# A change to a kernel

A Trainium2 kernel in raw Bass. Each change is traced through the code before it is run; then its result is given, and at the end why.

## The inputs

The reference program's inputs, by name, type and shape:

~~~text
x: float32 [4, 512, 256]
ctx_1024: float32 [4, 512, 256]
g_xattn: float32 [2]
g_ffn: float32 [2]
L0_xattn_Wq: float32 [256, 256]
L0_xattn_bq: float32 [256]
L0_xattn_Wk: float32 [256, 256]
L0_xattn_bk: float32 [256]
L0_xattn_Wv: float32 [256, 256]
L0_xattn_bv: float32 [256]
L0_xattn_Wo: float32 [256, 256]
L0_xattn_bo: float32 [256]
L0_ffn_router_w: float32 [8, 256]
L0_ffn_router_b: float32 [8]
L0_ffn_expert_weights: float32 [8, 256, 256]
L1_xattn_Wq: float32 [256, 256]
L1_xattn_bq: float32 [256]
L1_xattn_Wk: float32 [256, 256]
L1_xattn_bk: float32 [256]
L1_xattn_Wv: float32 [256, 256]
L1_xattn_bv: float32 [256]
L1_xattn_Wo: float32 [256, 256]
L1_xattn_bo: float32 [256]
L1_ffn_w1: float32 [1024, 256]
L1_ffn_w2: float32 [256, 1024]
~~~

## The kernel

This version passes the check below. Parts that the changes do not touch are left out, as marked.

~~~python
from contextlib import ExitStack
import concourse.bass as bass
from concourse import mybir
F32 = mybir.dt.float32
BF16 = mybir.dt.bfloat16
U32 = mybir.dt.uint32
ALU = mybir.AluOpType
ACT = mybir.ActivationFunctionType
AX = mybir.AxisListType
RADD = bass.bass_isa.ReduceOp.add
P = 128
B, S, D = 4, 512, 256
H, DH = 16, 16
L = 2
NP = L * B
NT = S // P
NC = D // P
NE = 8
HID = 4 * D
GH = 4
NG = H // GH
SLOTS = 6
KR = DH * SLOTS
MP = 3
LEAD = 6
RING = 4
LN_EPS = 1e-5
MOE_EPS = 1e-10
Q_EPS = 1e-5
MAGIC = 12582912.0
SCALE = DH ** -0.5
RT_BEFORE = (0, 3, 6, 10, 14, 19, 25)
RT_OPS = 30
class Count:
    def __init__(self):
        self.n, self.i, self.per = {}, None, {}
    def __call__(self, kind, mult=1, add=0):
        v = mult * self.n.get(kind, 0) + add
        d = mult * self.per.get(kind, 0)
        if self.i is None or d == 0:
            return max(v, 0) + 1
        assert v >= 0, (kind, v)
        return self.i * d + (v + 1)
    def index(self, kind, add=0):
        v, d = self.n.get(kind, 0) + add, self.per.get(kind, 0)
        return v if self.i is None or d == 0 else self.i * d + v
    def turn(self, kind):
        return self.n.get(kind, 0) % 2
    def add(self, kind, k=1):
        self.n[kind] = self.n.get(kind, 0) + k
def phase0_steps():
    out = [("LOAD0", ())]
    for l in range(L):
        for c in range(NC):
            out.append(("SPLIT", ("K", l, c, 2 * l + c)))
        if l == 0:
            out.append(("STATS", (0,)))
        for k in range(NT // 2):
            out.append(("VV", (l, k)))
        out.append(("VST", (l,)))
        if l == 0:
            out.append(("LN", (0,)))
    for c in range(NC):
        out.append(("XT", (c,)))
    for c in range(NC):
        out.append(("SPLIT", ("Q", 0, c, 4 + c)))
    return out
def post0_steps():
    at = [[] for _ in range(H * NT)]
    at[0] += [("XLOAD", (0,))]
    for c in range(NC):
        at[7 + c] += [("OT", (c,))]
        at[17 + c] += [("XT", (c,))]
        at[61] += [("XT", (c,))]
        at[62 + c] += [("SPLIT", ("Q", 1, c, 6 + c))]
    for k in range(NT // 2):
        at[10 + 2 * k] += [("OP", (0, k))]
    at[13] += [("STATS", (1,))]
    at[15] += [("LN", (1,))]
    at[20] += [("RT", ())]
    for k in range(len(RT_BEFORE)):
        at[21 + k] += [("RV", (k,))]
    for n in range(NT * NE // 2):
        at[28 + 2 * n] += [("ME", (n // (NE // 2), n % (NE // 2)))]
    at[58] += [("XSTORE", (0,)), ("STATS", (1,))]
    at[60] += [("LN", (1,))]
    return at
def post1_steps():
    at = [[] for _ in range(H * NT)]
# ... lines 90 to 104 left out
def period_steps(first, last, post):
    out = [("PERIOD", ())]
    for u in range(H):
        lead = not last or u + LEAD < H
        pv = u % GH == 0 and not (first and u == 0)
        for k in range(NT):
            out.append(("TILE", (u, k, lead, pv)))
            if u % GH == 0 and k == NT - 1:
                if pv:
                    out.append(("OE", ()))
                if u > 0 and not last:
                    out += [("RELOADQK", (u // GH - 1, 1)), ("RELOADV", (u // GH - 1, 1))]
                if u == 0 and not first:
                    out += [("RELOADQK", (NG - 1, 0)), ("RELOADV", (NG - 1, 0))]
            if u % GH == 1 and k == 1 and not (first and u == 1):
                out.append(("NT", ((u // GH - 1) % NG,)))
            if (u + LEAD) % GH == GH - 1 and lead and k == NT - 1:
                out.append(("M", ()))
            if (u + LEAD) % GH == 0 and k == 3 and (not last or u + LEAD <= H):
                out.append(("MT", (((u + LEAD) // GH - 1) % NG,)))
            if first and k == 0:
                out.append(("TERNARY", (u,)))
            out += post[u * NT + k] if post else []
    return out
def adds(kind, args):
    if kind == "TILE":
        return [("S", int(args[2])), ("T", 1), ("PV", GH * int(args[3]))]
    if kind == "LEAD":
        return [("S", 1)]
    if kind == "SPLIT":
        return [("SPLIT", 1), (f"P{args[3]}", 1)]
    if kind == "LASTPV":
        return [("PV", GH)]
    return [(kind, 1)]
def walk(steps, ops, n):
    for kind, args in steps:
        if kind in ops:
            ops[kind](*args)
        for k, v in adds(kind, args):
            n.add(k, v)
def loop(eng, times, steps, ops, n):
    n.per = {}
    for kind, args in steps:
        for k, v in adds(kind, args):
            n.per[k] = n.per.get(k, 0) + v
    with eng.Fori(0, times) as i:
        n.i = i
        walk(steps, ops, n)
    for k, v in n.per.items():
        n.add(k, v * (times - 1))
    n.i, n.per = None, {}
def program(eng, ops, n):
    ops.get("INIT", lambda: None)()
    walk(phase0_steps(), ops, n)
    walk([("RELOADQK", (g, 0)) for g in range(NG)], ops, n)
    ops.get("PREP", lambda: None)()
    loop(eng, B - 1, phase0_steps(), ops, n)
    ops.get("PHASE0_END", lambda: None)()
    walk([("RELOADV", (g, 0)) for g in range(NG)], ops, n)
    for u in range(LEAD):
        walk([("LEAD", (u, k)) for k in range(NT)], ops, n)
        walk([("M", ())] if u == GH - 1 else [("MT", (0,))] if u == GH else [], ops, n)
    walk(period_steps(True, False, None), ops, n)
    loop(eng, B - 1, period_steps(False, False, post0_steps()), ops, n)
    walk(period_steps(False, False, post0_steps()), ops, n)
    loop(eng, B - 2, period_steps(False, False, post1_steps()), ops, n)
    walk(period_steps(False, True, post1_steps()), ops, n)
    walk([("PERIOD", ())] + [("LASTPV", (k,)) for k in range(NT)] + [("OE", ()), ("NT", (NG - 1,))], ops, n)
    walk([s for steps in post1_steps() for s in steps], ops, n)
def build(nc, x, ctxT, g_xattn, g_ffn, Wq, bq, Wk, bk, Wv, bv, Wo, bo, rw, rb, ew, w1, w2, out):
    with ExitStack() as ctx:
        def sb(name, shape, dt=F32):
            return ctx.enter_context(nc.sbuf_tensor(name, shape, dt))
        def ps(name, shape, dt=F32):
            return ctx.enter_context(nc.psum_tensor(name, shape, dt))
        def sem(name):
            return ctx.enter_context(nc.semaphore(name))
        kd = nc.dram_tensor("kd", [NP, NC, P, SLOTS, S], BF16, kind="Internal").ap()
        qd = nc.dram_tensor("qd", [NP, NC, P, SLOTS, S], BF16, kind="Internal").ap()
        vd = nc.dram_tensor("vd", [NP, NT, P, H * 32], F32, kind="Internal").ap()
        x2d = nc.dram_tensor("x2d", [B, S, D], F32, kind="Internal").ap()
        wq = [sb(f"wq{l}", [P, NC, D]) for l in range(L)]
        wk = [sb(f"wk{l}", [P, NC, D]) for l in range(L)]
        wv = [sb(f"wv{l}", [P, NC, D]) for l in range(L)]
        wo = [sb(f"wo{l}", [P, NC, D]) for l in range(L)]
        bqc = sb("bqc", [P, L, NC])
        bkc = sb("bkc", [P, L, NC])
# ... lines 192 to 194 left out
        rbb = sb("rbb", [P, NE])
        moe = sb("moe", [P, NC, NE * D])
        w1q = sb("w1q", [P, NC, HID], BF16)
        w2q = sb("w2q", [P, HID // P, D], BF16)
# ... lines 199 to 219 left out
        on = sb("on", [P, NT, D])
# ... lines 221 to 238 left out
        hh = sb("hh", [P, NT, HID])
# ... lines 240 to 259 left out
        c_ffn = sem("c_ffn")
        c_late = sem("c_late")
        c_ks = sem("c_ks")
# ... lines 263 to 305 left out
        v_st = sem("v_st")
# ... lines 307 to 313 left out
        p_ln = sem("p_ln")
# ... lines 315 to 317 left out
        d_m = [sem(f"d_m{r}") for r in range(2)]
        dq = [sem(f"d_q{g}") for g in range(NG)]
        dk = [sem(f"d_k{g}") for g in range(NG)]
        dv = [sem(f"d_v_{g}") for g in range(NG)]
        def apart(eng, sm, v):
            if not isinstance(v, int):
                v = eng.to_reg(v)
                eng.wait_ge(c_pool, 1)
            return sm, v
        N_LATE = 4
        N_VEC = L + 4
        LN_OPS = NT
        ST_OPS = 2 * NT
        XQ_OPS = 11
        HQ_OPS = 6
        block = ctx.enter_context(nc.Block())
        @block.sync
        def _(sp):
            n = Count()
            def init():
                for one in (d_xin, d_xst, *d_p, *d_v, *d_m, *dq, *dk, *dv):
                    sp.sem_inc(one, 1)
                for w, d in ((wk, Wk), (wv, Wv), (wq, Wq)):
                    for l in range(L):
                        sp.dma_start(w[l][:], d[l].rearrange("(c p) o -> p c o", p=P)).then_inc(
                            c_wk if w is wk else c_load, 16)
                sp.wait_ge(d_ctx, 16)
                sp.wait_ge(d_x0, 16)
                for dst, src in ((hh[:, 0:2, :], w1.rearrange("(c p) o -> p c o", p=P)),
                                 (hh[:, 2:4, :].rearrange("p a (b o) -> p (a b) o", o=D),
                                  w2.rearrange("(c p) o -> p c o", p=P)),
                                 *((wo[l][:], Wo[l].rearrange("(c p) o -> p c o", p=P)) for l in range(L)),
                                 *((moe[:, c, :], ew[c * P:(c + 1) * P, :]) for c in range(NC))):
                    sp.dma_start(dst, src).then_inc(c_ffn if dst.tensor is hh[:].tensor else c_late, 16)
            def batch(l):
                return n.index("LOAD0", l * B - 1)
            def split(what, l, c, r):
                sp.wait_ge(*apart(sp, v_split, n("SPLIT", 3, 3)))
                if what == "K" or l == 0:
                    at = (kd if what == "K" else qd)[batch(l)]
                else:
                    at = qd[n.index("XLOAD", B - 1)]
                pr = pbuf[r]
                if what == "Q":
                    sp.dma_start(at[c, :, 0:3, :], pr[:, 0:3, :]).then_inc(d_p[r], 16)
                    sp.dma_start(at[c, :, 3:5, :], pr[:, 0:2, :]).then_inc(d_p[r], 16)
                    sp.dma_start(at[c, :, 5, :], pr[:, 0, :]).then_inc(d_p[r], 16)
                else:
                    sp.dma_start(at[c, :, 0:3, :], pr[:, 0:1, :].to_broadcast([P, 3, S])).then_inc(d_p[r], 16)
                    sp.dma_start(at[c, :, 3:5, :], pr[:, 1:2, :].to_broadcast([P, 2, S])).then_inc(d_p[r], 16)
                    sp.dma_start(at[c, :, 5, :], pr[:, 2, :]).then_inc(d_p[r], 16)
            def vstore(l):
                sp.wait_ge(*apart(sp, v_VV, n("VV")))
                sp.dma_start(vd[batch(l)].rearrange("k p f -> p k f"),
                             vst[l].rearrange("p k h f -> p k (h f)")).then_inc(d_v[l], 16)
            def reload_qk(g, ahead):
                for r in range(8):
                    sp.wait_ge(*apart(sp, d_p[r], n(f"P{r}", 48)))
                p = n.index("PERIOD", ahead - 1) if "PERIOD" in n.n else 0
                sp.wait_ge(*apart(sp, pe_t, n("T", 1, -NT)))
                c, r0 = g // 2, g % 2 * GH * DH
                for stack, dram, sm in ((qs, qd, dq), (ks, kd, dk)):
                    sp.dma_start(stack[0:KR, g * GH:(g + 1) * GH, :],
                                 dram[p, c, r0:r0 + GH * DH].rearrange("(h d) s t -> (d s) h t", h=GH)
                                 ).then_inc(sm[g], 16)
            def reload_v(g, ahead):
                for l in range(L):
                    sp.wait_ge(*apart(sp, d_v[l], n("VST", 8)))
                p = n.index("PERIOD", ahead - 1) if "PERIOD" in n.n else 0
                sp.wait_ge(*apart(sp, pe_pv, n("PV")))
                sp.dma_start(vg[:, :, g * GH:(g + 1) * GH, :].rearrange("p k h f -> p k (h f)"),
                             vd[p, :, :, g * GH * 32:(g + 1) * GH * 32].rearrange("k p f -> p k f")
                             ).then_inc(dv[g], 16)
            def max_rows(g):
                r = n.turn("MT")
                sp.wait_ge(*apart(sp, a_mt, n("MT", 1, 1)))
                for k in range(MP):
                    sp.dma_start(qs[KR + k:KR + k + 1, g * GH:(g + 1) * GH, :].rearrange("p h (t q) -> p (h t) q", q=P),
                                 mt[k * GH * NT:(k + 1) * GH * NT, r, :]).then_inc(d_m[r], 16)
            def xload(l):
                sp.wait_ge(*apart(sp, p_xb, n("XLOAD")))
                sp.wait_ge(v_ln, B * LN_OPS + 1)
                if l:
                    sp.wait_ge(d_xst, 16 * B + 1)
                b = n.index("XLOAD", -l * B)
                src = x if l == 0 else x2d
                sp.dma_start(xin[:], src[b].rearrange("(t p) d -> p t d", p=P)).then_inc(d_xin, 16)
            def xstore(l):
                b = n.index("XSTORE", -l * B)
                if l == 0:
                    sp.wait_ge(*apart(sp, v_ME, n("ME", 2)))
                    sp.dma_start(x2d[b].rearrange("(t p) d -> p t d", p=P), x1[:]).then_inc(d_xst, 16)
                else:
                    sp.wait_ge(*apart(sp, v_F2, n("F2")))
                    sp.dma_start(out[b].rearrange("(t p) d -> p t d", p=P), x1[:]).then_inc(d_xst, 16)
            program(sp, {"INIT": init, "SPLIT": split, "VST": vstore, "RELOADQK": reload_qk, "RELOADV": reload_v, "MT": max_rows,
                         "XLOAD": xload, "XSTORE": xstore}, n)
            sp.wait_ge(*apart(sp, d_xst, n("XSTORE", 16)))
            for r in range(8):
                sp.wait_ge(*apart(sp, d_p[r], n(f"P{r}", 48)))
            for l in range(L):
                sp.wait_ge(*apart(sp, d_v[l], n("VST", 8)))
        @block.gpsimd
        def _(pool):
            n = Count()
            g = nc.gpsimd
            def init():
                for one in (p_m, p_ln, p_xb):
                    pool.sem_inc(one, 1)
            def constants():
                for k, (dst, v) in enumerate(((identf[:], 0.0), (identb[:], 0.0), (halfs[:], -0.5), (mp[:], 0.0),
                                              (vst[0], 1.0), (vg[:], 1.0))):
                    g.memset(dst, v).then_inc(c_pool, 1)
                pool.wait_ge(c_pool, 6)
                g.iota(iota8[:], pattern=[[1, NE]], base=0, channel_multiplier=0,
                       allow_small_or_imprecise_dtypes=True).then_inc(c_pool, 1)
                pool.wait_ge(c_pool, 7)
                for m in (identf, identb):
                    g.affine_select(out=m[:], in_=m[:], compare_op=ALU.not_equal, fill=1.0, base=0,
                                    pattern=[[-1, P]], channel_multiplier=1).then_inc(c_pool, 1)
            def load0():
                b = n.index("LOAD0")
                pool.wait_ge(*apart(pool, v_ln, n("LN", LN_OPS)))
                pool.dma_start(xin[:], x[b].rearrange("(t p) d -> p t d", p=P)).then_inc(d_x0, 16)
                pool.wait_ge(*apart(pool, pe_VV, n("VV")))
                pool.dma_start(ctxb[:], ctxT[b].rearrange("(c p) t -> p c t", p=P)).then_inc(d_ctx, 16)
                if n.n.get("LOAD0", 0) == 0:
                    constants()
            def ln(src):
                pool.wait_ge(*apart(pool, v_st, n("STATS", ST_OPS, ST_OPS)))
                ve, r0, t0, r1 = (lnw[:, k, :] for k in range(4))
                steps = [lambda: g.tensor_scalar(ve, mv[:, :, 1], LN_EPS, None, ALU.add),
                         lambda: g.tensor_tensor(r0, ve, halfs[:], ALU.pow),
                         lambda: g.tensor_tensor(t0, r0, r0, ALU.mult),
                         lambda: g.tensor_tensor(t0, t0, ve, ALU.mult),
                         lambda: g.tensor_scalar(t0, t0, -0.5, 1.5, ALU.mult, ALU.add),
                         lambda: g.tensor_tensor(r1, r0, t0, ALU.mult)]
                for k, f in enumerate(steps):
                    f().then_inc(p_ln, 1)
                    pool.wait_ge(*apart(pool, p_ln, n("STATS", 6, k + 1)))
                if n.n.get("STATS", 0) == 0:
                    g.memset(ks[KR:KR + MP], -1.0).then_inc(c_ks, 1)
            def prep():
                pool.wait_ge(c_ks, 1)
                pool.wait_ge(c_wabs, 2)
                g.partition_all_reduce(wtot[:], wsum[:], P, RADD).then_inc(c_wsum, 1)
            def ternary(u):
                k, w = u // (H // 2), 2 * 2 * HID // H
                cols = slice(u % (H // 2) * w, u % (H // 2) * w + w)
                raw = hh[:, 2 * k:2 * k + 2, :].rearrange("p a b -> p (a b)")[:, cols]
                flat = (w1q, w2q)[k][:].rearrange("p a b -> p (a b)")[:, cols]
                pool.wait_ge(v_prep, 6)
                if u:
                    pool.wait_ge(c_ternary, 3 * u)
                g.tensor_scalar(flat, raw, wth[:, 2 + k:3 + k], None, ALU.is_lt).then_inc(c_ternary, 1)
                g.tensor_scalar(hr[:, 0:w], raw, wth[:, k:k + 1], None, ALU.is_gt).then_inc(c_ternary, 1)
                pool.wait_ge(c_ternary, 3 * u + 2)
                g.tensor_tensor(flat, hr[:, 0:w], flat, ALU.subtract).then_inc(c_ternary, 1)
            def m():
                r = n.turn("M")
                pool.wait_ge(*apart(pool, v_max, n("M", 4 * GH, 4 * GH)))
                pool.wait_ge(*apart(pool, pe_mt, n("M", 1, -1)))
                w = GH * NT
                p1, p2, p3 = (mp[:, r, k * w:(k + 1) * w] for k in range(MP))
                steps = [lambda: g.tensor_copy(p1, mx[:, r]),
                         lambda: g.tensor_tensor(mr[:, r], mx[:, r], p1, ALU.subtract),
                         lambda: g.tensor_copy(p2, mr[:, r]),
                         lambda: g.tensor_tensor(p3, mr[:, r], p2, ALU.subtract)]
                for k, f in enumerate(steps):
                    f().then_inc(p_m, 1)
                    pool.wait_ge(*apart(pool, p_m, n("M", 4, k + 1)))
            def xb(l):
                pool.wait_ge(*apart(pool, d_xin, n("XLOAD", 16, 16)))
                pool.wait_ge(c_prep, 2)
                pool.wait_ge(*apart(pool, d_xst, n("XSTORE", 16)))
                pool.wait_ge(*apart(pool, v_ln, n("LN", LN_OPS)))
                g.tensor_tensor(x1[:], xin[:], bob[:, l:l + 1, :].to_broadcast([P, NT, D]), ALU.add
                                ).then_inc(p_xb, 1)
            program(pool, {"INIT": init, "LOAD0": load0, "STATS": ln, "PREP": prep, "TERNARY": ternary, "M": m, "XLOAD": xb}, n)
        @block.tensor
        def _(pe):
            n = Count()
            mm = nc.tensor.matmul
            freed = {"VV": (v_VV, 1, 1), "SPLIT": (a_SPLIT, 2, 2), "XT": (a_XT, 1, 1), "OT": (a_OT, 1, 1),
                     "OP": (v_OP, 1, 1), "RT": (v_rt, RT_OPS, 1), "ME": (v_ME, 2, 2), "XB": (a_XB, 1, 1),
                     "F1": (a_F1, 1, 1), "HT": (a_HT, 1, 1), "F2": (v_F2, 1, 1)}
            use = {"k": 0, "banks": 6, "last": []}
            def reset():
                use["k"], use["last"] = 0, [None] * 2
            def bank(kind):
                b = use["k"] % use["banks"]
                if use["last"][b] is not None:
                    k, v = use["last"][b]
                    pe.wait_ge(freed[k][0], v)
                elif b == 0:
                    for k, (sm, per, _) in freed.items():
                        if n.n.get(k, 0) or n.per.get(k, 0):
                            pe.wait_ge(sm, n(k, per))
                use["last"][b] = (kind, n(kind, freed[kind][1], freed[kind][2]))
                use["k"] += 1
                return psX[:, b, :]
            def init():
                for one in (pe_s, pe_t, pe_pv, pe_mt, pe_nt, pe_SPLIT, pe_VV, pe_XT, pe_OT,
                            pe_OP, pe_RT, pe_ME, pe_XB, pe_F1, pe_HT, pe_F2):
                    pe.sem_inc(one, 1)
                pe.wait_ge(c_pool, 9)
                pe.wait_ge(c_wk, 16 * L)
            def load0():
                use["k"] = 0
                use["last"] = [(k, n(k, freed[k][1], -freed[k][1] * (1 - c))) for k in ("VV", "XT", "SPLIT")
                               for c in range(2)]
                pe.wait_ge(d_ctx, n("LOAD0", 16, 15))
            def split(what, l, c, r):
                o = bank("SPLIT")
                if what == "Q":
                    pe.wait_ge(a_XT, n("XT"))
                w, src = (wk[l], ctxb) if what == "K" else (wq[l], xnt)
                for k in range(NC):
                    i = mm(o, w[:, k, c * P:(c + 1) * P], src[:, k, :], start=k == 0, stop=k == NC - 1)
                i.then_inc(pe_SPLIT, 1)
            def vv(l, half):
                o = bank("VV")
                pe.wait_ge(c_load, 16 * 2 * L)
                for t in range(2):
                    for k in range(NC):
                        i = mm(o[:, t * D:(t + 1) * D], ctxb[:, k, (2 * half + t) * P:(2 * half + t + 1) * P],
                               wv[l][:, k, :], start=k == 0, stop=k == NC - 1)
                i.then_inc(pe_VV, 1)
            def xt(c):
                o = bank("XT")
                pe.wait_ge(v_ln, n("LN", LN_OPS))
                for t in range(NT):
                    i = nc.tensor.transpose(o[:, t * P:(t + 1) * P], xn[:, t, c * P:(c + 1) * P], identf[:])
                i.then_inc(pe_XT, 1)
            def s_tile(u, k, idx):
                h = u % H
                if k == 0 and h % GH == 0:
                    pe.wait_ge(dq[h // GH], idx)
                    pe.wait_ge(dk[h // GH], idx)
                pe.wait_ge(v_max, n("S", 1, -1))
                mm(psS[:, k % 2, :], qs[0:KR, h, k * P:(k + 1) * P], ks[0:KR, h, :], start=True, stop=True
                   ).then_inc(pe_s, 1)
            def t_tile(u, k):
                if k == 0 and u % GH == 0:
                    g = u // GH
                    r = g % 2
                    pe.wait_ge(d_m[r], n("PERIOD", 96, -96 + 48 * (g // 2 + 1)))
                pe.wait_ge(a_exp, n("T", 1, -1))
                mm(psT[:, k % 2, :], ks[0:KR + MP, u, k * P:(k + 1) * P], qs[0:KR + MP, u, :], start=True, stop=True
                   ).then_inc(pe_t, 1)
            def pv_tiles(u, k, back):
                g = (u // GH - 1) % NG
                if k == 0:
                    pe.wait_ge(dv[g], n("PERIOD", 16, -16 if g == NG - 1 else 0))
                    pe.wait_ge(a_oe, n("OE"))
                pe.wait_ge(a_exp, n("T", 1, -back))
                for j in range(GH):
                    mm(psO[32 * j:32 * j + 32, :], vg[:, k, g * GH + j, :], pt[:, j, k, :], start=k == 0,
                       stop=k == NT - 1, tile_position=(0, 32 * j)).then_inc(pe_pv, 1)
            def tile(u, k, lead, pv):
                if lead:
                    per = n("PERIOD", 16) if u + LEAD < H else n("PERIOD", 16, 16)
                    s_tile(u + LEAD, k, per)
                if pv:
                    pv_tiles(u, k, NT - 1)
                t_tile(u, k)
            def m_transpose(g):
                pe.wait_ge(a_mt, n("MT"))
                pe.wait_ge(v_norm, n("NT", 2))
                pe.wait_ge(p_m, n("MT", 4, 4))
                nc.tensor.transpose(psA[:, 0:P // 2].bitcast(BF16), mp[:, n.turn("MT"), :],
                                    identb[:]).then_inc(pe_mt, 1)
            def o_transpose(g):
                pe.wait_ge(a_oe, n("NT", 1, 1))
                pe.wait_ge(a_mt, n("MT"))
                pe.wait_ge(v_norm, n("NT", 2))
                r = n.turn("NT")
                for t in range(NT):
                    i = nc.tensor.transpose(psA[:, t * P:(t + 1) * P], osb[:, r, t * P:(t + 1) * P], identf[:])
                i.then_inc(pe_nt, 1)
            def ot(c):
                o = bank("OT")
                pe.wait_ge(v_norm, n("NT", 2))
                for t in range(NT):
                    i = nc.tensor.transpose(o[:, t * P:(t + 1) * P], on[:, t, c * P:(c + 1) * P], identf[:])
                i.then_inc(pe_OT, 1)
            def op(l, half):
                o = bank("OP")
                pe.wait_ge(a_OT, n("OT"))
                for t in range(2):
                    for k in range(NC):
                        tt = 2 * half + t
                        i = mm(o[:, t * D:(t + 1) * D], ont[:, k, tt * P:(tt + 1) * P], wo[l][:, k, :],
                               start=k == 0, stop=k == NC - 1)
                i.then_inc(pe_OP, 1)
            def router():
                o = bank("RT")
                pe.wait_ge(a_XT, n("XT"))
                for t in range(NT):
                    for k in range(NC):
                        i = mm(o[:, t * NE:(t + 1) * NE], xnt[:, k, t * P:(t + 1) * P], rwt[:, k, :],
                               start=k == 0, stop=k == NC - 1)
                i.then_inc(pe_RT, 1)
            def experts(t, e2):
                o = bank("ME")
                for k in range(NC):
                    i = mm(o, xnt[:, k, t * P:(t + 1) * P], moe[:, k, e2 * S:(e2 + 1) * S],
                           start=k == 0, stop=k == NC - 1)
                i.then_inc(pe_ME, 1)
            def xb():
                o = bank("XB").bitcast(BF16)
                pe.wait_ge(c_ternary, 3 * H)
                pe.wait_ge(v_xq, n("XQ", XQ_OPS))
                for c in range(NC):
                    for t in range(NT):
                        i = nc.tensor.transpose(o[:, c * S + t * P:c * S + (t + 1) * P], xi[:, t, c * P:(c + 1) * P],
                                                identb[:])
                i.then_inc(pe_XB, 1)
            def f1(t, half):
                o = bank("F1")
                pe.wait_ge(a_XB, n("XB"))
                for k in range(NC):
                    i = mm(o, xit[:, k, t * P:(t + 1) * P], w1q[:, k, half * S:(half + 1) * S],
                           start=k == 0, stop=k == NC - 1)
                i.then_inc(pe_F1, 1)
            def ht(t):
                o = bank("HT").bitcast(BF16)
                pe.wait_ge(v_hq, n("HT", HQ_OPS, HQ_OPS))
                for k in range(HID // P):
                    i = nc.tensor.transpose(o[:, k * P:(k + 1) * P], hq[:, t % 2, k * P:(k + 1) * P], identb[:])
                i.then_inc(pe_HT, 1)
            def f2(t):
                o = bank("F2")
                pe.wait_ge(a_HT, n("HT"))
                for k in range(HID // P):
                    i = mm(o[:, 0:D], hqt[:, t % 2, k, :], w2q[:, k, :], start=k == 0, stop=k == HID // P - 1)
                i.then_inc(pe_F2, 1)
            def phase0_end():
                pe.wait_ge(c_vec, 16 * N_VEC)
                pe.wait_ge(c_late, 16 * N_LATE)
                pe.wait_ge(c_ks, 1)
                use["banks"] = 2
                pe.wait_ge(a_SPLIT, n("SPLIT", 2))
                pe.wait_ge(a_XT, n("XT"))
                pe.wait_ge(v_VV, n("VV"))
            def lead(u, k):
                s_tile(u, k, 17)
            def last_pv(k):
                pv_tiles(H, k, NT - 1 - k)
            program(pe, {"INIT": init, "LOAD0": load0, "SPLIT": split, "VV": vv, "XT": xt, "PHASE0_END": phase0_end,
                         "LEAD": lead, "PERIOD": reset, "TILE": tile, "LASTPV": last_pv, "MT": m_transpose,
                         "NT": o_transpose, "OT": ot, "OP": op, "RT": router, "ME": experts, "XB": xb, "F1": f1,
                         "HT": ht, "F2": f2}, n)
        @block.scalar
        def _(act):
            n = Count()
            a = nc.scalar.activation
            use = {"k": 0, "banks": 6}
            def bank():
                b = use["k"] % use["banks"]
                use["k"] += 1
                return psX[:, b, :]
            def skip(*_):
                use["k"] += 1
            def reset():
                use["k"] = 0
            def init():
                for one in (a_exp, a_oe, a_mt, a_SPLIT, a_XT, a_OT, a_rexp, a_XB, a_F1, a_HT):
                    act.sem_inc(one, 1)
                def rows(v, w):
                    return v.rearrange("(a n) -> a n", a=1).to_broadcast([P, w])
# ... lines 689 to 698 left out
                act.wait_ge(c_bias, 16 * 3 * L)
            def split(what, l, c, b):
                o = bank()
                r = n.turn("SPLIT")
                bias = (bkc if what == "K" else bqc)[:, l, c:c + 1]
                act.wait_ge(pe_SPLIT, n("SPLIT", 1, 1))
                act.wait_ge(v_split, n("SPLIT", 3, -3))
                act.wait_ge(d_p[b], n(f"P{b}", 48))
                a(qf[:, r, :], o, ACT.Identity, bias=bias).then_inc(a_SPLIT, 1)
                a(pbuf[b][:, 0, :], o, ACT.Identity, bias=bias).then_inc(a_SPLIT, 1)
            def xt(c):
                o = bank()
                act.wait_ge(pe_XT, n("XT", 1, 1))
                act.wait_ge(pe_SPLIT, n("SPLIT"))
                act.wait_ge(pe_ME, n("ME"))
                act.wait_ge(pe_RT, n("RT"))
                a(xnt[:, c, :], o, ACT.Copy).then_inc(a_XT, 1)
            def ot(c):
                o = bank()
                act.wait_ge(pe_OT, n("OT", 1, 1))
                act.wait_ge(pe_OP, n("OP"))
                a(ont[:, c, :], o, ACT.Copy).then_inc(a_OT, 1)
            def tile(u, k, lead, pv):
                if pv:
                    act.wait_ge(pe_pv, n("PV", 1, GH))
                act.wait_ge(pe_t, n("T", 1, 1))
                a(pt[:, u % GH, k, :], psT[:, k % 2, :], ACT.Exp, scale=SCALE).then_inc(a_exp, 1)
            def oe():
                act.wait_ge(pe_pv, n("OE", 4 * GH, 4 * GH))
                act.wait_ge(pe_nt, n("OE", 1, -1))
                a(osb[:, n.turn("OE"), :], psO[:], ACT.Copy).then_inc(a_oe, 1)
            def mt_(g):
                r = n.turn("MT")
                act.wait_ge(pe_mt, n("MT", 1, 1))
                act.wait_ge(d_m[r], n("MT", 24, -24 * r))
                a(mt[:, r, :], psA[0:MP * GH * NT, 0:P // 2].bitcast(BF16), ACT.Copy).then_inc(a_mt, 1)
            def router(k):
                if k:
                    return
                act.wait_ge(v_rt, n("RT", RT_OPS, 3 - RT_OPS))
                a(rt[:, 2], rt[:, 1], ACT.Exp).then_inc(a_rexp, 1)
            def xb():
                o = bank().bitcast(BF16)
                act.wait_ge(pe_XB, n("XB", 1, 1))
                act.wait_ge(pe_F1, n("F1"))
                a(xit[:].rearrange("p c t -> p (c t)"), o, ACT.Copy).then_inc(a_XB, 1)
            def f1(t, half):
                o = bank()
                act.wait_ge(pe_F1, n("F1", 1, 1))
                act.wait_ge(v_hq, n("HQ", HQ_OPS))
                act.wait_ge(c_ternary, 3 * H)
                a(hh[:, t, half * S:(half + 1) * S], o, ACT.Gelu, scale=am[:, 2, t:t + 1]).then_inc(a_F1, 1)
            def ht(t):
                o = bank().bitcast(BF16)
                act.wait_ge(pe_HT, n("HT", 1, 1))
                act.wait_ge(pe_F2, n("HT", 1, -min(t, 1)))
                a(hqt[:, t % 2].rearrange("p k t -> p (k t)"), o, ACT.Copy).then_inc(a_HT, 1)
            def prep():
                act.wait_ge(c_vec, 16 * N_VEC)
                a(gt[:], gate[:], ACT.Tanh).then_inc(c_gate, 1)
                act.wait_ge(c_ffn, 16 * 2)
                for k in range(2):
                    if k:
                        act.wait_ge(c_wabs, 1)
                    a(hq[:].rearrange("p a b -> p (a b)"), hh[:, 2 * k:2 * k + 2, :].rearrange("p a b -> p (a b)"),
                      ACT.Abs, accum_out=wsum[:, k:k + 1]).then_inc(c_wabs, 1)
                act.wait_ge(c_wabs, 2)
            def phase0_end():
                use["banks"] = 2
                for r in range(6):
                    act.wait_ge(d_p[r], n(f"P{r}", 48))
                act.wait_ge(d_v[0], n("VST", 8))
            program(act, {"INIT": init, "LOAD0": reset, "SPLIT": split, "VV": skip, "XT": xt, "PREP": prep,
                          "PHASE0_END": phase0_end, "PERIOD": reset, "TILE": tile, "OE": oe, "MT": mt_, "OT": ot, "OP": skip, "RT": skip,
                          "RV": router,
                          "ME": skip, "XB": xb, "F1": f1, "HT": ht, "F2": skip}, n)
        @block.vector
        def _(dve):
            n = Count()
            v = nc.vector
            use = {"k": 0, "banks": 6}
            def bank():
                b = use["k"] % use["banks"]
                use["k"] += 1
                return psX[:, b, :]
            def skip(*_):
                use["k"] += 1
            def reset():
                use["k"] = 0
            def init():
                for one in (v_hr, v_prep, v_max, v_norm, v_split, v_VV, v_ln, v_st, v_OP, v_rt,
                            v_ME, v_xq, v_hq, v_F2):
                    dve.sem_inc(one, 1)
                dve.wait_ge(c_bias, 16 * 3 * L)
                dve.wait_ge(c_pool, 9)
            def stats(src):
                xs = x1 if src else xin
                dve.wait_ge(v_ln, n("LN", LN_OPS))
                if src:
                    dve.wait_ge(v_OP, n("OP"))
                    dve.wait_ge(v_ME, n("ME", 2))
                else:
                    dve.wait_ge(d_x0, n("STATS", 16, 15))
                for t in range(NT):
                    v.bn_stats(st[:, t, :], xs[:, t, :]).then_inc(v_st, 1)
                for t in range(NT):
                    dve.wait_ge(*apart(dve, v_st, n("STATS", ST_OPS, t + 1)))
                    v.bn_aggr(mv[:, t, :], st[:, t, :]).then_inc(v_st, 1)
            def ln(src):
                xs = x1 if src else xin
                dve.wait_ge(v_xq, n("XQ", XQ_OPS))
                dve.wait_ge(p_ln, n("LN", 6, 6))
                dve.wait_ge(pe_XT, n("XT"))
                for t in range(NT):
                    v.tensor_scalar(xn[:, t, :], xs[:, t, :], mv[:, t, 0:1], lnw[:, 3, t:t + 1], ALU.subtract,
                                    ALU.mult).then_inc(v_ln, 1)
            def split(what, l, c, b):
                skip()
                r = n.turn("SPLIT")
                dve.wait_ge(a_SPLIT, n("SPLIT", 2, 2))
                dve.wait_ge(v_split, n("SPLIT", 3))
                v.tensor_tensor(qt[:, r, :], qf[:, r, :], pbuf[b][:, 0, :], ALU.subtract).then_inc(v_split, 1)
                dve.wait_ge(v_split, n("SPLIT", 3, 1))
                v.tensor_copy(pbuf[b][:, 1, :], qt[:, r, :]).then_inc(v_split, 1)
                dve.wait_ge(v_split, n("SPLIT", 3, 2))
                v.tensor_tensor(pbuf[b][:, 2, :], qt[:, r, :], pbuf[b][:, 1, :], ALU.subtract).then_inc(v_split, 1)
            def vv(l, half):
                o = bank()
                dve.wait_ge(pe_VV, n("VV", 1, 1))
                dve.wait_ge(d_v[l], n("VST", 8, -8 * l))
                v.tensor_tensor(vst[l][:, 2 * half:2 * half + 2, :, 0:DH], o.rearrange("p (k h d) -> p k h d", k=2, d=DH),
                                bvb[:, l:l + 1, :].rearrange("p a (h d) -> p a h d", d=DH).to_broadcast([P, 2, H, DH]),
                                ALU.add).then_inc(v_VV, 1)
            def prep():
                dve.wait_ge(c_gate, 1)
                for l in range(L):
                    v.tensor_scalar(bob[:, l, :], bob[:, l, :], gt[:, l:l + 1], None, ALU.mult).then_inc(c_prep, 1)
                dve.wait_ge(c_wsum, 1)
                v.tensor_scalar(wmean[:], wtot[:], 1.0 / (D * HID), Q_EPS, ALU.mult, ALU.max).then_inc(v_prep, 1)
                dve.wait_ge(v_prep, 2)
                v.tensor_scalar(wth[:, 0:2], wmean[:], 0.5, None, ALU.mult).then_inc(v_prep, 1)
                v.tensor_scalar(wth[:, 2:4], wmean[:], -0.5, None, ALU.mult).then_inc(v_prep, 1)
                v.tensor_scalar(dqf[:, 0:1], wmean[:, 0:1], 1.0 / 127.0, None, ALU.mult).then_inc(v_prep, 1)
                v.tensor_scalar(dqf[:, 1:2], wmean[:, 1:2], gt[:, 3:4], 1.0 / 127.0, ALU.mult, ALU.mult).then_inc(v_prep, 1)
                dve.wait_ge(v_prep, 6)
            def phase0_end():
                use["banks"] = 2
            def maxima(u, k):
                w = GH * NT
                r, m = n.n.get("S", 0) // w % 2, n.n.get("S", 0) % w
                if m == 0:
                    dve.wait_ge(p_m, n("M", 4, -4))
                dve.wait_ge(pe_s, n("S", 1, 1))
                v.tensor_reduce(mx[:, r, m:m + 1], psS[:, k % 2, :], AX.X, ALU.max).then_inc(v_max, 1)
            def tile(u, k, lead, pv):
                if lead:
                    maxima(u, k)
            def norm(g):
                dve.wait_ge(pe_nt, n("NT", 1, 1))
                o = psA[:].rearrange("p (t j f) -> p t j f", j=GH, f=32)
                dve.wait_ge(v_norm, n("NT", 2))
                v.reciprocal(rinv[:], o[:, :, :, DH]).then_inc(v_norm, 1)
                dve.wait_ge(v_norm, n("NT", 2, 1))
                if g == 0:
                    dve.wait_ge(pe_OT, n("OT"))
                v.tensor_tensor(on[:, :, g * GH * DH:(g + 1) * GH * DH].rearrange("p t (j d) -> p t j d", d=DH),
                                o[:, :, :, 0:DH], rinv[:].unsqueeze(3).to_broadcast([P, NT, GH, DH]), ALU.mult
                                ).then_inc(v_norm, 1)
            def op(l, half):
                o = bank()
                dve.wait_ge(pe_OP, n("OP", 1, 1))
                dve.wait_ge(p_xb, n("XLOAD"))
                xs = x1[:, 2 * half:2 * half + 2, :].rearrange("p t d -> p (t d)")
                v.scalar_tensor_tensor(out=xs, in0=o, scalar=gt[:, l:l + 1], in1=xs, op0=ALU.mult, op1=ALU.add
                                       ).then_inc(v_OP, 1)
            def logits():
                use["logits"] = bank()
# ... lines 876 to 878 left out
                def link(ins, held=True):
                    count[0] += 1
                    ins.then_inc(v_rt, 1)
                    if held:
                        dve.wait_ge(v_rt, n("RT", RT_OPS, count[0] - RT_OPS))
                lg, cent, ex, pr, top, e1, e2 = (rt[:, k] for k in range(7))
                mxl, sm, rs, tw, wr, acc, ra, sc = (rsm[:, k] for k in range(8))
                def bc(m):
                    return m.unsqueeze(2).to_broadcast([P, NT, NE])
# ... lines 888 to 926 left out
            def experts(t, e2):
                o = bank()
                dve.wait_ge(pe_ME, n("ME", 1, 1))
                dve.wait_ge(v_ln, n("LN", LN_OPS))
                for k in range(2):
                    e = 2 * e2 + k
                    dve.wait_ge(v_ME, n("ME", 2, k))
                    v.scalar_tensor_tensor(out=x1[:, t, :], in0=o[:, k * D:(k + 1) * D], scalar=coef[:, t, e:e + 1],
                                           in1=x1[:, t, :], op0=ALU.mult, op1=ALU.add).then_inc(v_ME, 1)
            def xq():
                count = [0]
                def link(ins, held=True):
                    count[0] += 1
                    ins.then_inc(v_xq, 1)
                    if held:
                        dve.wait_ge(v_xq, n("XQ", XQ_OPS, count[0]))
# ... lines 943 to 953 left out
                for k in range(2):
                    link(v.tensor_scalar(xi[:, 2 * k:2 * k + 2, :].rearrange("p a b -> p (a b)"),
                                         xn[:, 2 * k:2 * k + 2, :].rearrange("p a b -> p (a b)"), MAGIC, None,
                                         ALU.subtract), held=False)
                assert count[0] == XQ_OPS
            def hquant(t):
                count = [0]
                def link(ins):
                    count[0] += 1
                    ins.then_inc(v_hq, 1)
                    dve.wait_ge(v_hq, n("HQ", HQ_OPS, count[0]))
                dve.wait_ge(a_F1, n("F1", 1, 2 * t + 2 - 2 * NT))
                dve.wait_ge(pe_HT, n("HQ", 1, -min(t, 1)))
                dve.wait_ge(v_F2, n("F2"))
                big, inv, deq = am[:, 4, t:t + 1], am[:, 5, t:t + 1], am[:, 3, t:t + 1]
                link(v.tensor_reduce(big, hh[:, t, :], AX.X, ALU.max, apply_absolute_value=True))
                link(v.tensor_scalar(big, big, Q_EPS, None, ALU.max))
                link(v.tensor_scalar(deq, big, dqf[:, 1:2], None, ALU.mult))
                link(v.reciprocal(inv, big))
                link(v.tensor_scalar(inv, inv, 127.0, None, ALU.mult))
                v.tensor_scalar(hr[:], hh[:, t, :], inv, MAGIC, ALU.mult, ALU.add).then_inc(v_hr, 1)
                dve.wait_ge(v_hr, n("HQ", 1, 1))
                link(v.tensor_scalar(hq[:, t % 2, :], hr[:], MAGIC, None, ALU.subtract))
                assert count[0] == HQ_OPS
            def f2(t):
                o = bank()
                dve.wait_ge(pe_F2, n("F2", 1, 1))
                dve.wait_ge(v_ln, n("LN", LN_OPS))
                v.scalar_tensor_tensor(out=x1[:, t, :], in0=o[:, 0:D], scalar=am[:, 3, t:t + 1], in1=x1[:, t, :],
                                       op0=ALU.mult, op1=ALU.add).then_inc(v_F2, 1)
            program(dve, {"INIT": init, "LOAD0": reset, "STATS": stats, "LN": ln, "SPLIT": split, "VV": vv, "XT": skip,
                          "PREP": prep, "PHASE0_END": phase0_end, "LEAD": maxima, "PERIOD": reset, "TILE": tile, "NT": norm, "OT": skip, "OP": op,
                          "RT": logits, "RV": router, "ME": experts, "XQ": xq, "XB": skip, "F1": skip, "HQ": hquant, "HT": skip,
                          "F2": f2}, n)
def kernel(**inputs):
    import numpy as np
    import concourse.bacc as bacc
    from concourse.bass_utils import run_bass_kernel_spmd
    nc = bacc.Bacc("TRN2", target_bir_lowering=False, num_devices=1)
    arrays = {}
    def arg(name, a):
        a = np.ascontiguousarray(a)
        arrays["in_" + name] = a
        return nc.dram_tensor("in_" + name, a.shape, mybir.dt.from_np(a.dtype), kind="ExternalInput").ap()
    def both(key, turn):
        out = []
        for l in range(L):
            a = np.asarray(inputs[f"L{l}_xattn_{key}"])
            if key in ("bq", "bk"):
                a = a.reshape(NC, P)
            out.append(arg(f"{key}{l}", a.T if turn else a))
        return out
    x = arg("x", inputs["x"])
    ctxT = arg("ctxT", np.asarray(inputs["ctx_1024"]).transpose(0, 2, 1))
    gx, gf = arg("g_xattn", inputs["g_xattn"]), arg("g_ffn", inputs["g_ffn"])
    wq, bq, wk, bk = both("Wq", True), both("bq", True), both("Wk", True), both("bk", True)
    wv, bv, wo, bo = both("Wv", True), both("bv", False), both("Wo", True), both("bo", False)
    rw = arg("router_w", np.asarray(inputs["L0_ffn_router_w"]).T)
    rb = arg("router_b", inputs["L0_ffn_router_b"])
    ew = arg("experts", np.asarray(inputs["L0_ffn_expert_weights"]).transpose(1, 0, 2).reshape(D, NE * D))
    w1 = arg("w1", np.asarray(inputs["L1_ffn_w1"]).T)
    w2 = arg("w2", np.asarray(inputs["L1_ffn_w2"]).T)
    out = nc.dram_tensor("out", (B, S, D), F32, kind="ExternalOutput").ap()
    build(nc, x, ctxT, gx, gf, wq, bq, wk, bk, wv, bv, wo, bo, rw, rb, ew, w1, w2, out)
    r = run_bass_kernel_spmd(nc, [arrays], core_ids=[0])
    return r.results[0]["out"]
~~~

## The check

Each version is built for the chip and then run in the instruction-level simulator with its race detector on. The run must end, and the outputs must be finite and agree with the reference within bounds. A version can fail by a data race, a semaphore race, a deadlock, NaN or inf, wrong values, a read of memory that it has not written, or a refusal by the build. The simulator fills memory that was never written with NaN and refuses most reads of bytes that still belong to an earlier tile. The race detector takes semaphore waits and drains, with what follows from them, as order. Queue order serves between TensorE's matmuls and transposes, except in the row-tile case below; on another engine it does not order a compute instruction's write after an earlier compute instruction's read, whatever the distance. It also counts as data races, when nothing orders them, two engines on one PSUM bank and 32-partition quadrant, reads included; two matmuls from different row tiles of one tiling mode into one bank and quadrant; and two Pool instructions in which different Q7 cores both read or both write the same 16 partitions, the cores being counted from each operand's start partition. A wait on an engine's compute instruction covers its earlier compute instructions. Most reads of SBUF or PSUM bytes last written under another tensor's name are refused, padding included.

## Change 1, to the kernel above

~~~diff
--- before.py
+++ after.py
@@ -157,13 +157,12 @@
     ops.get("INIT", lambda: None)()
     walk(phase0_steps(), ops, n)
     walk([("RELOADQK", (g, 0)) for g in range(NG)], ops, n)
-    ops.get("PREP", lambda: None)()
     loop(eng, B - 1, phase0_steps(), ops, n)
-    ops.get("PHASE0_END", lambda: None)()
+    walk([("PHASE0_END", ()), ("WSUM", ())], ops, n)
     walk([("RELOADV", (g, 0)) for g in range(NG)], ops, n)
     for u in range(LEAD):
         walk([("LEAD", (u, k)) for k in range(NT)], ops, n)
-        walk([("M", ())] if u == GH - 1 else [("MT", (0,))] if u == GH else [], ops, n)
+        walk([("M", ())] if u == GH - 1 else [("MT", (0,)), ("SCALES", ())] if u == GH else [], ops, n)
     walk(period_steps(True, False, None), ops, n)
     loop(eng, B - 1, period_steps(False, False, post0_steps()), ops, n)
     walk(period_steps(False, False, post0_steps()), ops, n)
@@ -493,7 +492,7 @@
                 pool.wait_ge(*apart(pool, v_ln, n("LN", LN_OPS)))
                 g.tensor_tensor(x1[:], xin[:], bob[:, l:l + 1, :].to_broadcast([P, NT, D]), ALU.add
                                 ).then_inc(p_xb, 1)
-            program(pool, {"INIT": init, "LOAD0": load0, "STATS": ln, "PREP": prep, "TERNARY": ternary, "M": m, "XLOAD": xb}, n)
+            program(pool, {"INIT": init, "LOAD0": load0, "STATS": ln, "WSUM": prep, "TERNARY": ternary, "M": m, "XLOAD": xb}, n)
         @block.tensor
         def _(pe):
             n = Count()
@@ -768,7 +767,7 @@
                 for r in range(6):
                     act.wait_ge(d_p[r], n(f"P{r}", 48))
                 act.wait_ge(d_v[0], n("VST", 8))
-            program(act, {"INIT": init, "LOAD0": reset, "SPLIT": split, "VV": skip, "XT": xt, "PREP": prep,
+            program(act, {"INIT": init, "LOAD0": reset, "SPLIT": split, "VV": skip, "XT": xt, "WSUM": prep,
                           "PHASE0_END": phase0_end, "PERIOD": reset, "TILE": tile, "OE": oe, "MT": mt_, "OT": ot, "OP": skip, "RT": skip,
                           "RV": router,
                           "ME": skip, "XB": xb, "F1": f1, "HT": ht, "F2": skip}, n)
@@ -982,7 +981,7 @@
                 v.scalar_tensor_tensor(out=x1[:, t, :], in0=o[:, 0:D], scalar=am[:, 3, t:t + 1], in1=x1[:, t, :],
                                        op0=ALU.mult, op1=ALU.add).then_inc(v_F2, 1)
             program(dve, {"INIT": init, "LOAD0": reset, "STATS": stats, "LN": ln, "SPLIT": split, "VV": vv, "XT": skip,
-                          "PREP": prep, "PHASE0_END": phase0_end, "LEAD": maxima, "PERIOD": reset, "TILE": tile, "NT": norm, "OT": skip, "OP": op,
+                          "SCALES": prep, "PHASE0_END": phase0_end, "LEAD": maxima, "PERIOD": reset, "TILE": tile, "NT": norm, "OT": skip, "OP": op,
                           "RT": logits, "RV": router, "ME": experts, "XQ": xq, "XB": skip, "F1": skip, "HQ": hquant, "HT": skip,
                           "F2": f2}, n)
 def kernel(**inputs):
~~~

### Trace

1. The hunks.
- `program`: the `PREP` call after the first phase 0 is removed. `PHASE0_END` now goes through `walk`, followed by a new step `WSUM`. `SCALES` follows `("MT", (0,))` at lead `u == GH`.
- Pool: `prep` runs at `WSUM`; it touches `c_ks`, `c_wabs`, `c_wsum`, `wsum`, `wtot`.
- ScalarE: `prep` runs at `WSUM`, after its `phase0_end`; it touches `c_vec`, `c_gate`, `c_ffn`, `c_wabs`, `gate`, `gt`, `hh`, `hq`, `wsum`.
- VectorE: `prep` runs at `SCALES`; it touches `c_gate`, `c_prep`, `c_wsum`, `v_prep`, `gt`, `wtot`, `bob`, `wmean`, `wth`, `dqf`.

2. Do the new kinds disturb the counts? `adds` returns `[(kind, 1)]`, so the keys `PHASE0_END`, `WSUM` and `SCALES` appear in `n.n`. No printed `n(...)` names them, and `freed` does not hold them. `walk` calls `ops[kind](*())`, which fits functions without arguments. Both steps lie outside `loop`, so `n.per` is empty. Every wait value stays as it was.

3. Can the waits of the moved blocks be met?
- ScalarE: `c_vec >= 96` and `c_ffn >= 32`. SP issues the two `c_ffn` loads in `init`, after `d_ctx` and `d_x0` reach 16, which needs only Pool's first `load0`. The increments of `c_vec` are not printed.
- Pool: `c_ks >= 1` comes from its own memset in the first `ln`; `c_wabs >= 2` comes from ScalarE's two Abs instructions, which wait on nothing from Pool after phase 0.
- VectorE at `SCALES` has issued the maxima of leads 0 to 4, 20 reductions. It waits for `c_gate` and `c_wsum`. Pool's order is `WSUM`, then `M` at u = 3, so `partition_all_reduce` is issued before `m` waits for `v_max >= 17`, which the 16 maxima of u = 0..3 meet before `SCALES`.
- TensorE's lead 5 waits on `v_max` for two tiles back; VectorE resumes after `prep`. ScalarE's `mt_` follows its `prep` and waits on `pe_mt`, which needs `p_m` from that `M`.
No cycle forms.

4. Do the readers of the VectorE results still follow the writes? `ternary` waits `v_prep >= 6`: the init increment plus five writes gives 6. Its first trip, u = 0, is in the first period, after `SCALES`. `xb` waits `c_prep >= 2` before reading `bob`. `op` and `hquant` read `gt` and `dqf` on VectorE in later periods, behind `dve.wait_ge(c_gate, 1)` and `dve.wait_ge(v_prep, 6)`. These readers are covered.

5. `hq` is written by the Abs instructions in `prep`, now after phase 0. Could it share bytes with a phase 0 buffer still in use? The allocations of `hq`, `pbuf` and `vst` are left out. The printed `phase0_end` on ScalarE now precedes `prep`: with each of P0..P5 counted 4 times it waits `d_p[r] >= 4*48 + 1 = 193`, and with `VST` = 8 it waits `d_v[0] >= 65`. Those are the full counts of four batches: three DMAs of 16 per split, one DMA of 16 per batch on `d_v[0]`. The `hq` write thus comes after the last stores from `pbuf[0..5]` and `vst[0]`. The next writer of `hq` is `hquant`, behind `c_wsum` and so behind `c_wabs >= 2`.

6. `hh` is read by Abs as the raw weights. Who writes it before? SP's two loads, waited by `c_ffn >= 32`. The next printed writer is the Gelu in `f1`, which waits `c_ternary >= 48`; `ternary` follows `v_prep >= 6`, then `c_wsum`, then `c_wabs >= 2`. No printed phase 0 step writes `hh`, so the later read finds the same data.

7. New neighbours on Pool. Before `partition_all_reduce` stands the last `ln` of batch 3, where each of six steps is followed by a wait on `p_ln`; its memset branch depends on `n.n["STATS"] == 0` and is not traced inside the loop. After it stands `m`, whose first waits are `v_max >= 17` and `pe_mt >= 1`; neither covers `c_wsum`. The Trainium skill, "GPSIMD Engine Reference", warns that consecutive Pool instructions are no barrier between Q7 cores. Do the two share data? The reduce reads `wsum` and writes `wtot`; `m` reads `mx` and writes `mp` and `mr`, so no bytes are common. The check's rule on different cores counts cores from each operand's start partition; the printed slices `wsum[:]`, `wtot[:]`, `mx[:, r]` and `mp[:, r, ...]` take their tensors from the first partition, so the same core maps to the same 16 partitions. The allocations are not printed, and how the detector treats a cross-partition reduce the Trainium skill does not say.

8. New neighbours on ScalarE and VectorE. ScalarE ends `prep` with `act.wait_ge(c_wabs, 2)` before `mt_`. On VectorE the preceding reduction writes `mx` from `psS`, and `prep` touches neither. `prep` has no PSUM operand and never calls `bank`, so `use["k"]` is unchanged on all three engines.

9. Weighing. No deadlock, count error or unwritten read follows from the printed lines. The riskiest new access is the `hq` write after phase 0, closed by `act.wait_ge(d_p[r], n(f"P{r}", 48))` and the `d_v[0]` wait. The pair of `partition_all_reduce` and the first copy in `m` without a wait between them is the remaining possible race report. The version is expected to pass.

Verdict before the run: it passes the check (chance of passing: 72 in 100).

### Result

The version failed with a data race.

~~~text
RaceCondition: Serialization hazard (Pool instruction with Q7 core 0 writing SBUF partitions 96-111 then Pool instruction with Q7 core 6 writing SBUF partitions 96-111): the earlier instruction is Pool instruction #23 and engine Pool is only synchronized with Pool instructions through #22 when the current instruction issues; two Q7 cores both reading, or both writing, the same 16 SBUF partitions at the same time can corrupt data and hang the Pool engine (seen on trn2 hardware). Make the Pool engine wait for the earlier instruction's completion before it issues the current one.
Earlier instruction:
I-937 :  PL Memset wait:S[p_ln]>=7 out=[dt.bfloat16@ks_set+786432:[[8192, 3], [1, 8192]]] mode=Const constant=49024  update:S[c_ks]++1
Current instruction:
I-965 :  PL TensorScalarPtr wait:S[v_st]>=R[Pool_tmp_961] out=[dt.float32@lnw_set:[[16, 128], [1, 4]]] in=[dt.float32@mv_set+1:[[8, 128], [2, 4]], 0.00001] op0=AluOpType.add reverse0=False op1=AluOpType.bypass reverse1=False apply_transpose=False is_tensor_scalar_addr=False is_scalar_tensor_tensor=False is_tensor_tensor_scan=False negate_second_output=False  update:S[p_ln]++1
~~~

## Trying a fix

The message pairs two Pool writes. The earlier memset, waiting `p_ln` >= 7 and raising `c_ks`, writes `ks[KR:KR + MP]`; KR is 96, and counting from there makes it core 0. The current instruction is the first `ln` step of a loop trip, where core 6 writes partitions 96-111 of `lnw`. Its `v_st` wait does not cover the memset. Before the change, `prep` stood between them with `pool.wait_ge(c_ks, 1)`; moving `PREP` past the loop removed that order. The wait belongs directly behind the memset, in the branch taken only once. The move also dropped an order behind `partition_all_reduce`: VectorE's `c_wsum` wait used to precede the next `v_st`, whereas `m` now waits only for `v_max` and `pe_mt`. Pool therefore needs its own `c_wsum` wait.

~~~diff
--- before.py
+++ after.py
@@ -457,8 +457,10 @@
                 if n.n.get("STATS", 0) == 0:
                     g.memset(ks[KR:KR + MP], -1.0).then_inc(c_ks, 1)
+                    pool.wait_ge(c_ks, 1)
             def prep():
                 pool.wait_ge(c_ks, 1)
                 pool.wait_ge(c_wabs, 2)
                 g.partition_all_reduce(wtot[:], wsum[:], P, RADD).then_inc(c_wsum, 1)
+                pool.wait_ge(c_wsum, 1)
             def ternary(u):
                 k, w = u // (H // 2), 2 * 2 * HID // H
~~~

Pool now waits for the memset before the loop's first `lnw` write, and for the reduce before the first copy in `m`. Both waits follow their own increments, so neither adds a deadlock or changes a count. The remaining risk is a left-out allocation: `hq` may share bytes with a buffer whose last use is not ordered before the later Abs, or another order once lent by the early `prep` may be missing. A pass is more likely. Chance of passing: 79 in 100.

The patched version passed the check.

The run confirms that the named race is gone and that no other is reported; the patched version was not run on a chip. The wait behind the memset cures the fault and keeps the move. A single `pool.wait_ge(c_ks, 1)` just before the loop would also serve. "Pool therefore needs its own `c_wsum` wait" is not proven. The `c_wsum` wait gives up any overlap of the reduce with the first copy in `m`.

## Why change 1 failed

The deciding rule comes from the check's text: two unordered Pool instructions may not write the same 16 partitions from different Q7 cores, the cores being counted from each operand's start partition. Before the change, the wait that opened Pool's `prep` protected these lines. The waits left between them, on `v_ln`, `pe_VV`, `v_st` and, through `apart`, `c_pool`, do not follow from the memset.

The message says such overlap can corrupt data and hang Pool, as seen on trn2 hardware. The Trainium skill, "GPSIMD Engine Reference", agrees that consecutive Pool instructions are no barrier between cores.

The trace in hindsight. No step listed what the waits of `prep` ordered at their old place. Step 3 treated the wait only as something to satisfy: "`c_ks >= 1` comes from its own memset in the first `ln`". Step 7 set the memset aside with "its memset branch depends on `n.n["STATS"] == 0` and is not traced inside the loop". The branch indeed runs only before the loop, but its completion still mattered to the next Pool instruction. The gap left between the first phase 0 and the loop went unvisited. Step 7 had the right rule and applied it to another pair.

The counts 96, 17, 193 and 65 recount correctly. Step 9 called `partition_all_reduce` followed by the first copy in `m` without a wait "the remaining possible race report"; that was false, since the memset pair remained and was the one reported. Whether the suspected pair is a fault is not settled here: the first run stopped at the memset pair, and the patched version has a wait on `c_wsum` between the two.

To carry over. When a block is moved later in an engine's program, list the waits that leave the old place and check what each one ordered for the instructions that now become neighbours there. On Pool, check in particular an instruction whose operand starts at a partition other than 0.
